# Overlapping the last part of the audio front end (magnitude, phase, reciprocal) with the first attention round, with front-end buffers placed anew in the shared SBUF area

A Trainium2 kernel in raw Bass, reviewed for correctness before it was run.

## The reference

~~~python
import numpy as np
import jax
import jax.numpy as jnp
def _softmax(x, axis=-1):
    return jax.nn.softmax(x, axis=axis)
def _gelu(x):
    return jax.nn.gelu(x, approximate=True)
def _silu(x):
    return jax.nn.silu(x)
def _sigmoid(x):
    return jax.nn.sigmoid(x)
def _layernorm(x, axis=-1, eps=1e-05):
    m = jnp.mean(x, axis=axis, keepdims=True)
    v = jnp.var(x, axis=axis, keepdims=True)
    return (x - m) / jnp.sqrt(v + eps)
def _scatter_add(tgt, idx, src, axis=0):
    return tgt.at[idx].add(src)
def _segment_sum(src, seg, n):
    return jax.ops.segment_sum(src, seg, n)
kernel_name = 'mk_audio_tower_d1_tok_audfeat512_r4_236433'
def setup_inputs(seed: int=0):
    np.random.seed(seed)
    _w = jnp.asarray
    def _rec_inputs():
        import jax
        import jax.numpy as jnp
        _rk = jax.random.key(seed)
        x = -0.0003702 + 0.999946 * jax.random.normal(jax.random.fold_in(_rk, 1), (16, 64, 750), jnp.float32)
        return x
    x = _rec_inputs()
    def _L0_tok_setup():
        import jax, jax.numpy as jnp
        import numpy as np
        PATCH_SIZE = 200
        EMBED_DIM = 128
        IN_FEATURES = 2 * (PATCH_SIZE // 2 + 1)
        HIDDEN = 4 * IN_FEATURES
        key = jax.random.key(seed)
        k_x, k_w1, k_b1, k_w2, k_b2 = jax.random.split(key, 5)
        scale1 = 1.0 / np.sqrt(IN_FEATURES)
        scale2 = 1.0 / np.sqrt(HIDDEN)
        return {'x': jax.random.normal(k_x, (64, 64, 1000), dtype=jnp.float32), 'w1': jax.random.normal(k_w1, (IN_FEATURES, HIDDEN), dtype=jnp.float32) * scale1, 'b1': jax.random.normal(k_b1, (HIDDEN,), dtype=jnp.float32) * scale1, 'w2': jax.random.normal(k_w2, (HIDDEN, EMBED_DIM), dtype=jnp.float32) * scale2, 'b2': jax.random.normal(k_b2, (EMBED_DIM,), dtype=jnp.float32) * scale2}
    _L0_tok_all = _L0_tok_setup()
    _L0_tok_in = {k: v for k, v in _L0_tok_all.items() if k in ('w1', 'b1', 'w2', 'b2')}
    del _L0_tok_all
    def _L0_attn_setup():
        import jax, jax.numpy as jnp
        import numpy as np
        HEADS = 8
        DIM_HEAD = 64
        SCALE = DIM_HEAD ** (-0.5)
        DIM = 128
        INNER = HEADS * DIM_HEAD
        def sparsemax(z):
            n = z.shape[-1]
            z_sorted = jnp.flip(jnp.sort(z, axis=-1), axis=-1)
            cssv = jnp.cumsum(z_sorted, axis=-1)
            r = jnp.arange(1, n + 1, dtype=z.dtype)
            support = 1.0 + r * z_sorted > cssv
            k = jnp.sum(support, axis=-1, keepdims=True)
            tau = (jnp.take_along_axis(cssv, k - 1, axis=-1) - 1.0) / k.astype(z.dtype)
            return jnp.maximum(z - tau, 0.0)
        key = jax.random.key(seed)
        k1, k2, k3, k4 = jax.random.split(key, 4)
        B, N = (2, 512)
        x = jax.random.normal(k1, (B, N, DIM), dtype=jnp.float32)
        W_qkv = jax.random.normal(k2, (DIM, 3 * INNER), dtype=jnp.float32) * DIM ** (-0.5)
        W_out = jax.random.normal(k3, (INNER, DIM), dtype=jnp.float32) * INNER ** (-0.5)
        b_out = jax.random.normal(k4, (DIM,), dtype=jnp.float32) * 0.02
        return {'x': x, 'W_qkv': W_qkv, 'W_out': W_out, 'b_out': b_out}
    _L0_attn_all = _L0_attn_setup()
    _L0_attn_in = {k: v for k, v in _L0_attn_all.items() if k in ('W_qkv', 'W_out', 'b_out')}
    del _L0_attn_all
    def _L0_ffn_setup():
        import jax, jax.numpy as jnp
        import numpy as np
        B, T, D = (4, 2048, 128)
        E, F, CAP = (8, 512, 1024)
        key = jax.random.key(seed)
        ks = jax.random.split(key, 6)
        s = 0.02
        return {'x': jax.random.normal(ks[0], (B, T, D), dtype=jnp.float32), 'Wr': jax.random.normal(ks[1], (D, E), dtype=jnp.float32) * s, 'W1': jax.random.normal(ks[2], (E, D, F), dtype=jnp.float32) * s, 'b1': jax.random.normal(ks[3], (E, F), dtype=jnp.float32) * s, 'W2': jax.random.normal(ks[4], (E, F, D), dtype=jnp.float32) * s, 'b2': jax.random.normal(ks[5], (E, D), dtype=jnp.float32) * s}
    _L0_ffn_all = _L0_ffn_setup()
    _L0_ffn_in = {k: v for k, v in _L0_ffn_all.items() if k in ('Wr', 'W1', 'b1', 'W2', 'b2')}
    del _L0_ffn_all
    return {'x': x, 'L0_tok_w1': _L0_tok_in['w1'], 'L0_tok_b1': _L0_tok_in['b1'], 'L0_tok_w2': _L0_tok_in['w2'], 'L0_tok_b2': _L0_tok_in['b2'], 'L0_attn_W_qkv': _L0_attn_in['W_qkv'], 'L0_attn_W_out': _L0_attn_in['W_out'], 'L0_attn_b_out': _L0_attn_in['b_out'], 'L0_ffn_Wr': _L0_ffn_in['Wr'], 'L0_ffn_W1': _L0_ffn_in['W1'], 'L0_ffn_b1': _L0_ffn_in['b1'], 'L0_ffn_W2': _L0_ffn_in['W2'], 'L0_ffn_b2': _L0_ffn_in['b2']}
def reference(x, L0_tok_w1, L0_tok_b1, L0_tok_w2, L0_tok_b2, L0_attn_W_qkv, L0_attn_W_out, L0_attn_b_out, L0_ffn_Wr, L0_ffn_W1, L0_ffn_b1, L0_ffn_W2, L0_ffn_b2):
    import jax
    import jax.numpy as jnp
    def _L0_tok_ref(x, w1, b1, w2, b2):
        import jax, jax.numpy as jnp
        import numpy as np
        PATCH_SIZE = 200
        EMBED_DIM = 128
        IN_FEATURES = 2 * (PATCH_SIZE // 2 + 1)
        HIDDEN = 4 * IN_FEATURES
        B, C, T = x.shape
        P = PATCH_SIZE
        pad = -T % P
        if pad:
            x = jnp.pad(x, ((0, 0), (0, 0), (0, pad)))
            T = T + pad
        S = T // P
        xp = x.reshape(B, C, S, P)
        fr = jnp.fft.rfft(xp, axis=-1)
        feats = jnp.concatenate([jnp.abs(fr), jnp.angle(fr)], axis=-1)
        h = jax.nn.gelu(feats @ w1 + b1, approximate=False)
        out = h @ w2 + b2
        return out.reshape(B, C * S, EMBED_DIM)
    def _L0_attn_ref(x, W_qkv, W_out, b_out):
        import jax, jax.numpy as jnp
        import numpy as np
        HEADS = 8
        DIM_HEAD = 64
        SCALE = DIM_HEAD ** (-0.5)
        DIM = 128
        INNER = HEADS * DIM_HEAD
        def sparsemax(z):
            n = z.shape[-1]
            z_sorted = jnp.flip(jnp.sort(z, axis=-1), axis=-1)
            cssv = jnp.cumsum(z_sorted, axis=-1)
            r = jnp.arange(1, n + 1, dtype=z.dtype)
            support = 1.0 + r * z_sorted > cssv
            k = jnp.sum(support, axis=-1, keepdims=True)
            tau = (jnp.take_along_axis(cssv, k - 1, axis=-1) - 1.0) / k.astype(z.dtype)
            return jnp.maximum(z - tau, 0.0)
        B, N, _ = x.shape
        qkv = x @ W_qkv
        q, k, v = jnp.split(qkv, 3, axis=-1)
        def to_heads(t):
            return t.reshape(B, N, HEADS, DIM_HEAD).transpose(0, 2, 1, 3)
        q, k, v = (to_heads(q), to_heads(k), to_heads(v))
        sim = jnp.einsum('bhid,bhjd->bhij', q, k) * SCALE
        attn = sparsemax(sim)
        out = jnp.einsum('bhij,bhjd->bhid', attn, v)
        out = out.transpose(0, 2, 1, 3).reshape(B, N, INNER)
        return out @ W_out + b_out
    def _L0_ffn_ref(x, Wr, W1, b1, W2, b2):
        import jax, jax.numpy as jnp
        import numpy as np
        B, T, D = (4, 2048, 128)
        E, F, CAP = (8, 512, 1024)
        Bb, Tt, Dd = x.shape
        N = Bb * Tt
        C = min(CAP, N)
        x_flat = x.reshape(N, Dd)
        logits = x_flat @ Wr
        probs = jax.nn.softmax(logits, axis=0)
        vals, idx = jax.lax.top_k(probs.T, C)
        selected = x_flat[idx]
        h = jax.nn.gelu(jnp.einsum('ecd,edf->ecf', selected, W1) + b1[:, None, :], approximate=False)
        out_e = jnp.einsum('ecf,efd->ecd', h, W2) + b2[:, None, :]
        weighted = vals[..., None] * out_e
        output = jnp.zeros_like(x_flat).at[idx.reshape(-1)].add(weighted.reshape(-1, Dd))
        return output.reshape(Bb, Tt, Dd)
    h = _L0_tok_ref(x, L0_tok_w1, L0_tok_b1, L0_tok_w2, L0_tok_b2)
    h = h + _L0_attn_ref(_layernorm(h, axis=-1), L0_attn_W_qkv, L0_attn_W_out, L0_attn_b_out)
    h = h + _L0_ffn_ref(_layernorm(h, axis=-1), L0_ffn_Wr, L0_ffn_W1, L0_ffn_b1, L0_ffn_W2, L0_ffn_b2)
    return h
_drawn_inputs = setup_inputs
def setup_inputs(seed=0):
    import zlib
    import numpy as np
    out = dict(_drawn_inputs(seed))
    spreads = {}
    factors = {'L0_tok_b1': 6.599,
     'L0_tok_b2': 8.0,
     'L0_attn_b_out': 8.0,
     'L0_ffn_Wr': 64.0,
     'L0_ffn_W1': 64.0,
     'L0_ffn_b1': 64.0,
     'L0_ffn_W2': 64.0,
     'L0_ffn_b2': 64.0}
    for name, (base, spread) in spreads.items():
        noise = np.random.default_rng([zlib.crc32(name.encode()), seed]).standard_normal(out[name].shape)
        drawn = base * np.exp(spread * noise) if base else spread * noise
        out[name] = jnp.asarray(drawn.astype(out[name].dtype))
    for name, factor in factors.items():
        out[name] = (out[name] * factor).astype(out[name].dtype)
    return out
~~~

## The kernel before

This version passed the check below.

Parts that the change does not touch are left out, as marked.

~~~python
import math
from contextlib import ExitStack
import numpy as np
import concourse.bass as bass
from concourse import mybir
ds = bass.ds
class Tally:
    def __init__(self, sem):
        self.sem, self.base, self.k = sem, 0, 0
    def up(self, n=1):
        self.k += n
        return self.base + self.k
    def now(self):
        return self.base + self.k
    def enter(self, i, start, per):
        self.start, self.per, self.outer = start, per, self.base + self.k
        self.base, self.k = self.outer + (i - start) * per, 0
    def leave(self, trips):
        assert self.k == self.per, (self.k, self.per)
        self.base, self.k = self.outer + trips * self.per, 0
class Counts:
    def __init__(self, sems):
        self.t = {n: Tally(s) for n, s in sems.items()}
    def up(self, name, n=1):
        return self.t[name].up(n)
    def job(self, s):
        return s, self.t[f"slot{s}"].up()
    def enter(self, i, start, per):
        self.loop = per
        for n, k in per.items():
            self.t[n].enter(i, start, k)
    def leave(self, trips):
        for n in self.loop:
            self.t[n].leave(trips)
PLAN = [("turn", 0), ("turn", 1), ("out", 1), ("score", 4), ("mix", 0), ("relu", 2), ("score", 5), ("mix", 1),
        ("relu", 3), ("emb", 0),
        ("turn", 2), ("turn", 3), ("score", 6), ("mix", 2), ("score", 7), ("mix", 3), ("hid", 0), ("col2", 0),
        ("col1", 0), ("relu", 4), ("qk", 0), ("qk", 1), ("relu", 5), ("qk", 2), ("qk", 3), ("v", 0), ("v", 1),
        ("turn", 4), ("turn", 5), ("next", 0), ("mix", 4), ("next", 1), ("relu", 6), ("mix", 5), ("logit", 0),
        ("out", 0), ("relu", 7), ("hid", 1),
        ("turn", 6), ("turn", 7), ("next", 2), ("mix", 6), ("next", 3), ("mix", 7), ("relu next", 0),
        ("hid", 2), ("relu next", 1), ("hid", 3)]
NO_JOB = ("mix", "relu", "relu next")
BEFORE = ("emb", "col1", "qk", "v", "next", "relu next")
AFTER = (("out", 1), ("col2", 0), ("logit", 0))
START = [("first", 0), ("first", 1), ("first", 2), ("first", 3), ("emb", 0), ("col1", 0), ("qk", 0), ("qk", 1),
         ("qk", 2), ("qk", 3), ("next", 0), ("next", 1), ("v", 0), ("v", 1), ("next", 2), ("next", 3),
         ("hid", 0), ("hid", 1), ("relu next", 0), ("hid", 2), ("relu next", 1), ("hid", 3)]
END = [("out", 1), ("col2", 0), ("logit", 0)]
STEPS = [("residual", 1), ("second norm", 0), ("largest", 2), ("thresholds", 2), ("embeddings", 0), ("settle", 2),
         ("first norm", 0), ("largest", 3), ("thresholds", 3), ("settle", 3), ("largest", 0), ("logits", 0),
         ("thresholds", 0), ("residual", 0), ("settle", 0), ("largest", 1), ("thresholds", 1), ("settle", 1)]
STEPS_BEFORE = ("embeddings", "first norm") + tuple((s, d) for s in ("largest", "thresholds", "settle") for d in (0, 1))
STEPS_AFTER = (("residual", 1), "second norm", "logits")
def steps(first, last):
    skip = (STEPS_AFTER if first else ()) + (STEPS_BEFORE if last else ())
    return [(step, n) for step, n in STEPS if step not in skip and (step, n) not in skip]
def walk(c, plan, skip=()):
    at = 0
    for kind, n in plan:
        job = None
        if kind not in NO_JOB:
            if kind not in skip and (kind, n) not in skip:
                job = c.job(at % 3)
            at += 1
        elif kind == "mix" and n % 4 == 0:
            c.heads = c.job(3)
        if kind not in skip and (kind, n) not in skip:
            yield kind, n, job
def per_round(rounds):
    n = {f"slot{s}": 0 for s in range(4)}
    at = 0
    for kind, k in PLAN:
        if kind not in NO_JOB:
            n[f"slot{at % 3}"] += rounds
            at += 1
        elif kind == "mix" and k % 4 == 0:
            n["slot3"] += rounds
    return n
def audio_tower(nc, x, tok_w1, tok_b1, tok_w2, tok_b2, w_qkv, w_out, b_out, w_r, e_w1, e_b1, e_w2, e_b2,
                cos_c, sin_c, out):
    f32, bf16, i32 = mybir.dt.float32, mybir.dt.bfloat16, mybir.dt.int32
    ALU, ACT, AX = mybir.AluOpType, mybir.ActivationFunctionType, mybir.AxisListType
    RMAX, RADD = bass.bass_isa.ReduceOp.max, bass.bass_isa.ReduceOp.add
    P = 128
    B, CH, T = x.shape
    PATCH = 200
    S = -(-T // PATCH)
    BINS = PATCH // 2 + 1
    HALF = PATCH // 2
    HID = tok_w1.shape[1]
    D = tok_w2.shape[1]
    MT = 7
    MW = -(-HID // MT)
    MS = [min(MW, HID - MW * m) for m in range(MT)]
    ROWS = B * CH
    PARTS = ROWS * S // 1024
    XT = ROWS // P
    NTOK = ROWS * S
    NT = NTOK // P
    G = NTOK // 512
    SEQ = NTOK // B
    HEADS, DH = 8, 64
    INNER = HEADS * DH
    E = w_r.shape[1]
    F = e_w1.shape[2]
    CAP = min(1024, NTOK)
    CT = CAP // P
    EPS = 1e-5
    TINY = 1e-36
    SIGN, PI_BITS = -2147483648, 0x40490FDB
    LOWEST = -3.0e38
    rows2 = nc.dram_tensor("rows2", (NTOK, D), f32, kind="Internal").ap()
    ctx = ExitStack()
    with ctx:
        def sb(name, shape, dt=f32):
            return ctx.enter_context(nc.sbuf_tensor(name, shape, dt))
        def carve(name, words):
            area = sb(name, [P, words])
            def stage():
                at = [0]
                def cut(shape, dt=f32):
                    n = math.prod(shape[1:]) * (1 if dt != bf16 else 0.5)
                    lo = at[0]
                    at[0] += int(n)
                    assert at[0] <= words, (name, at[0])
                    v = area[0:shape[0], lo:at[0]]
                    if dt != f32:
                        v = v.bitcast(dt)
                    if len(shape) == 2:
                        return v
                    if len(shape) == 3:
                        return v.rearrange("p (a b) -> p a b", b=shape[2])
                    return v.rearrange("p (a b c) -> p a b c", b=shape[2], c=shape[3])
                return cut
            return stage
        front = carve("front", 23552)
        back = carve("back", 3 * NTOK)
        cut = front()
        x_cur = cut([P, 2, S * PATCH])
        even = cut([P, 2 * S, BINS])
        odd = cut([P, 2 * S, HALF - 1])
        even_t = cut([BINS, 1024])
        odd_t = cut([HALF - 1, 1024])
        re = [cut([BINS, 1024]) for i in range(2)]
        im = [cut([BINS, 1024]) for i in range(2)]
        pi_im = cut([BINS, 1024])
        re_sq = cut([BINS, 1024])
        im_sq = cut([BINS, 1024])
        mag_sq = cut([BINS, 1024])
        den = cut([BINS, 1024])
        cosb = cut([BINS, BINS])
        sinb = cut([HALF - 1, BINS])
        cut = back()
        f_mag = cut([BINS, NTOK])
        f_ang = cut([BINS, NTOK])
        f_cor = cut([BINS, NTOK])
        w1m = sb("w1m", [BINS, HID])
        w1a = sb("w1a", [BINS, HID])
        b1c = sb("b1c", [MW, MT])
        w2t = sb("w2t", [MW, MT, D])
        b2b = sb("b2b", [P, D])
        bob = sb("bob", [P, D])
        wqkv = sb("wqkv", [P, 3 * INNER])
        wo = sb("wo", [P, INNER // P, D])
        wr = sb("wr", [P, E])
        h = sb("h", [P, NT, D])
        hid = sb("hid", [MW, MT, 512])
        stats = sb("stats", [P, 4, 6])
        mv = sb("mv", [P, 4, 2])
        var_eps = sb("var_eps", [P, 4])
# ... lines 172 to 175 left out
        xn2 = sb("xn2", [P, 4, D])
        cut = front()
        qk = [cut([P, 8, 512]) for i in range(2)]
        v_sb = [cut([P, 4, INNER]) for i in range(2)]
        NS = 4
# ... lines 181 to 187 left out
        x2_t = cut([P, 512])
        emb = sb("emb", [P, 512])
        xcur = sb("xcur", [P, 512])
        top = sb("top", [P, 8, 16])
# ... lines 192 to 209 left out
        BITS = 30
# ... lines 211 to 216 left out
        not_before = sb("not_before", [P, P])
        cut = front()
        pr = cut([P, E, NT])
        seg32 = cut([P, E, NT])
# ... lines 221 to 252 left out
        ps = [ctx.enter_context(nc.psum_tensor(f"ps{i}", [P, 1024], f32)) for i in range(4)]
        names = ["slot0", "slot1", "slot2", "slot3",
                 "full0", "full1", "full2", "full3",
                 "free0", "free1", "free2", "free3",
                 "x_in", "zero_ok", "basis_in", "tok_w_in", "att_w_in", "const", "fold", "fold_used", "re_ok", "im_ok", "sq_ok", "msq_ok",
                 "mag_ok", "den_ok", "ratio_ok", "atan_ok", "feat_ok", "ve_ok", "rstd_ok", "xn_ok",
                 "xn2_ok", "relu_ok", "tau_ok", "more_ok", "pool_held", "held", "anymore_ok", "rows_out",
                 "mx_in", "mx_ok", "ex_in", "ex_ok", "sm_in", "sm_ok", "pr_ok", "round_ok", "rest_ok", "vals_ok", "cnt_in", "rk_in", "hot_ok",
                 "slots_ok", "ew_in0", "ew_in1", "xg_in0", "xg_in1", "xg_used", "y_ok", "y_out", "y_free", "ew_used"]
        sems = {n: None if n.startswith("slot") and n[4:].isdigit() else ctx.enter_context(nc.semaphore(n))
# ... lines 263 to 279 left out
        def _(sp):
# ... lines 281 to 284 left out
            with sp.Fori(0, NTOK // 1024) as i:
                sp.wait_ge(sems["fold_used"], i + 1)
                sp.dma_start(x_cur[:, :, 0:T], xr[ds(i * (2 * P), 2 * P), :].rearrange("(t p) n -> p t n", p=P))\
                    .then_inc(sems["x_in"], 16)
            sp.dma_start(w1m[:, :], tok_w1[0:BINS, :]).then_inc(sems["tok_w_in"], 16)
            sp.dma_start(w1a[:, :], tok_w1[BINS:2 * BINS, :]).then_inc(sems["tok_w_in"], 16)
            for m in range(MT):
                sp.dma_start(w2t[0:MS[m], m, :], tok_w2[m * MW:m * MW + MS[m], :]).then_inc(sems["tok_w_in"], 16)
                sp.dma_start(b1c[0:MS[m], m:m + 1], tok_b1[m * MW:m * MW + MS[m]].rearrange("(p a) -> p a", a=1))\
                    .then_inc(sems["tok_w_in"], 16)
            sp.dma_start(b2b[:, :], tok_b2.partition_broadcast(P)).then_inc(sems["tok_w_in"], 16)
            sp.dma_start(bob[:, :], b_out.partition_broadcast(P)).then_inc(sems["tok_w_in"], 16)
            sp.dma_start(wqkv[:, :], w_qkv).then_inc(sems["att_w_in"], 16)
            sp.dma_start(wo[:, :, :], w_out.rearrange("(k p) d -> p k d", p=P)).then_inc(sems["att_w_in"], 16)
# ... lines 299 to 321 left out
        def _(g):
# ... lines 323 to 339 left out
            g.engine_nop().then_inc(sems["const"], 1)
            def power():
                g.wait_ge(sems["ve_ok"], c.up("ve_ok"))
                g.tensor_tensor(rstd[:, :], var_eps[:, :], minus_half[:, :], ALU.pow)\
                    .then_inc(sems["rstd_ok"], 1)
            def anymore(d):
                g.wait_ge(sems["more_ok"], c.up("more_ok"))
                g.sem_inc(sems["pool_held"], 1)
                g.partition_all_reduce(more_all[:, d % 2, :], more[:, d % 2, :], P, RMAX)\
                    .then_inc(sems["anymore_ok"], 1)
            def attention_round(first=False, last=False):
                for step, n in steps(first, last):
                    if step in ("first norm", "second norm"):
                        power()
                    elif step == "thresholds":
                        anymore(n)
            def squares(i):
                g.wait_ge(sems["re_ok"], i + 1)
                if i:
                    g.wait_ge(sems["msq_ok"], i)
                g.tensor_tensor(re_sq[:, :], re[i % 2][:, :], re[i % 2][:, :], ALU.mult)
                g.wait_ge(sems["im_ok"], i + 1)
                g.tensor_tensor(im_sq[:, :], im[i % 2][:, :], im[i % 2][:, :], ALU.mult)
                g.drain()
                g.engine_nop().then_inc(sems["sq_ok"], 1)
            squares(0)
            for i in range(PARTS):
                if i + 1 < PARTS:
                    squares(i + 1)
                g.wait_ge(sems["den_ok"], i + 1)
                g.tensor_tensor(f_ang[:, i * 1024:(i + 1) * 1024], im[i % 2][:, :], den[:, :], ALU.mult)\
                    .then_inc(sems["ratio_ok"], 1)
            power()
            anymore(0)
            anymore(1)
            attention_round(first=True)
            with g.Fori(0, G // 2 - 2) as r:
                c.enter(r, 0, {"ve_ok": 4, "more_ok": 8})
                for _ in range(2):
                    attention_round()
                c.leave(G // 2 - 2)
            for _ in range(2):
                attention_round()
            attention_round(last=True)
            power()
            g.wait_ge(sems["mx_in"], 1)
            g.partition_all_reduce(c8[1][:, :], c8[0][:, :], P, RMAX).then_inc(sems["mx_ok"], 1)
            g.wait_ge(sems["sm_in"], 1)
            g.partition_all_reduce(c8[3][:, :], c8[2][:, :], P, RADD).then_inc(sems["sm_ok"], 1)
            g.wait_ge(sems["ex_ok"], 1)
            g.tensor_copy(vals[:, :, :, 0], iota_r[:, 0:NT].unsqueeze(1).to_broadcast([P, E, NT]))
# ... lines 391 to 399 left out
            def gather(e, p):
# ... lines 401 to 403 left out
                for s in range(CT):
                    g.indirect_dma_start(xg[p][:, s, :], None, rows2[:, :],
                                         bass.IndirectOffsetOnAxis(ap=gather_at[p][:, s:s + 1], axis=0))\
                        .then_inc(sems[f"xg_in{p}"], 16)
            def scatter(e, p, first=False):
                g.wait_ge(sems["y_ok"], e + 1)
                if not first:
                    g.wait_ge(sems["y_out"], e * (16 * CT))
                g.sem_inc(sems["y_free"], 1)
# ... lines 413 to 419 left out
            gather(2, 0)
            scatter(0, 0, first=True)
            with g.Fori(0, (E - 4) // 2) as n:
                for p in range(2):
# ... lines 424 to 430 left out
        def _(a):
            c = Counts(sems)
            a.dma_start(cosb[:, :], cos_c).then_inc(sems["basis_in"], 16)
            a.dma_start(sinb[:, :], sin_c).then_inc(sems["basis_in"], 16)
            def filled(job):
                a.wait_ge(sems[f"full{job[0]}"], job[1])
            def empty(job, dst, cols, func=ACT.Copy, **kw):
                filled(job)
                s = job[0]
                a.activation(dst, ps[s][:, 0:cols], func, **kw).then_inc(sems[f"free{s}"], 1)
            def columns(i):
                for s, (k, dst) in enumerate(((BINS, even_t), (HALF - 1, odd_t))):
                    filled(c.job(s))
                    for t in range(2):
                        last = a.activation(
                            dst[:, t * 512:(t + 1) * 512].rearrange("k (r s) -> k s r", s=S),
                            ps[s][0:k, t * 512:(t + 1) * 512].rearrange("k (s r) -> k s r", s=S), ACT.Copy)
                    last.then_inc(sems[f"free{s}"], 1)
            def real_imaginary(i):
                if i > 1:
                    a.wait_ge(sems["ratio_ok"], i - 1)
                filled(c.job(2))
                a.activation(re[i % 2][:, :], ps[2][0:BINS, :], ACT.Copy).then_inc(sems["free2"], 1)
                a.drain().then_inc(sems["re_ok"], 1)
                filled(c.job(3))
                a.activation(im[i % 2][:, :], ps[3][0:BINS, :], ACT.Identity, bias=zero[0:BINS, :])\
                    .then_inc(sems["free3"], 1)
                a.drain().then_inc(sems["im_ok"], 1)
            def half_phase(groups):
                for t in groups:
                    a.wait_ge(sems["ratio_ok"], t // 2 + 1)
                    a.activation(f_ang[:, t * 512:(t + 1) * 512], f_ang[:, t * 512:(t + 1) * 512], ACT.Arctan)\
                        .then_inc(sems["atan_ok"], 1)
            a.wait_ge(sems["zero_ok"], 1)
            columns(0)
            real_imaginary(0)
            for i in range(PARTS):
                if i + 1 < PARTS:
                    columns(i + 1)
                a.wait_ge(sems["msq_ok"], i + 1)
                a.activation(f_mag[:, i * 1024:(i + 1) * 1024], mag_sq[:, :], ACT.Sqrt).then_inc(sems["mag_ok"], 1)
                if i + 1 < PARTS:
                    real_imaginary(i + 1)
            half_phase(range(2))
            a.wait_ge(sems["tok_w_in"], 16 * (4 + 2 * MT))
            def attention_round(t, p, plan=PLAN, skip=()):
                for kind, n, job in walk(c, plan, skip):
                    if kind in ("first", "hid"):
                        filled(job)
                        for m in range(2 * n, min(2 * n + 2, MT)):
                            last = a.activation(hid[0:MS[m], m, :], ps[job[0]][0:MS[m], m % 2 * 512:(m % 2 + 1) * 512],
                                                ACT.Gelu, bias=b1c[0:MS[m], m:m + 1])
                        last.then_inc(sems[f"free{job[0]}"], 1)
                    elif kind == "emb":
                        empty(job, emb[:, :], 512)
                        if type(t) is int and t < 0:
                            half_phase(range(2, G))
                    elif kind == "col1":
                        empty(job, xcur[:, :], 512)
                    elif kind == "col2":
                        empty(job, x2_t[:, :], 512)
                    elif kind == "qk":
                        empty(job, qk[1 - p][:, 2 * n:2 * n + 2, :].rearrange("p a n -> p (a n)"), 1024,
                              scale=DH ** -0.5 if n < 2 else 1.0)
                    elif kind == "v":
                        empty(job, v_sb[1 - p][:, 2 * n:2 * n + 2, :].rearrange("p a n -> p (a n)"), 1024)
                    elif kind in ("score", "next"):
                        empty(job, sc[n % NS][:, :, :].rearrange("p a n -> p (a n)"), 1024)
                    elif kind in ("relu", "relu next"):
                        a.wait_ge(sems["tau_ok"], (t + 1 if kind == "relu next" else t) * 4 + (n // 2 + 1))
                        for r in range(4):
                            a.activation(prob[n % NS][:, r, :], sc[n % NS][:, r, :], ACT.Relu,
                                         bias=minus_tau[:, n // 2 % 2, n % 2 * 4 + r:n % 2 * 4 + r + 1])
                        a.drain().then_inc(sems["relu_ok"], 1)
                    elif kind == "turn":
                        empty(job, prob_t[n % 2][:, :, :].rearrange("p a n -> p (a n)"), 1024)
                    elif kind == "mix" and n % 4 == 3:
                        empty(c.heads, o_t[:, :, :].rearrange("p a n -> p (a n)"), 1024)
            attention_round(-1, 1, START)
            attention_round(0, 0, skip=AFTER)
            with a.Fori(0, G // 2 - 2) as r:
# ... lines 512 to 515 left out
            attention_round(G - 3, 1)
            attention_round(G - 2, 0, skip=("hid",))
            attention_round(G - 1, 1, skip=("hid",) + BEFORE)
            attention_round(G, 0, END)
            a.wait_ge(sems["ex_in"], 1)
# ... lines 521 to 547 left out
        def _(t_):
# ... lines 549 to 561 left out
            with t_.Fori(0, NTOK // 1024) as i:
                c.enter(i, 0, {"fold": 2} | {f"slot{s}": 1 for s in range(4)})
                jobs = [c.job(s) for s in range(4)]
                for s, (src, k) in enumerate(((even, BINS), (odd, HALF - 1))):
                    t_.wait_ge(sems["fold"], c.up("fold"))
                    o = slot(jobs[s])
                    for q in range(2 * S):
                        last = nc.tensor.transpose(o[0:k, q * P:(q + 1) * P], src[:, q, :], ident[:, :])
                    done(jobs[s], last)
                t_.wait_ge(sems["basis_in"], 32)
                for s, basis, cols in ((2, cosb, even_t), (3, sinb, odd_t)):
                    emptied(jobs[s - 2])
                    o = slot(jobs[s])
                    for q in range(2):
                        last = mm(o[0:BINS, q * 512:(q + 1) * 512], basis[:, :], cols[:, q * 512:(q + 1) * 512],
                                  start=True, stop=True)
                    done(jobs[s], last)
                c.leave(NTOK // 1024)
            def attention_round(t, p, plan=PLAN, skip=()):
                c.hidden = {s: (s, c.t[f"slot{s}"].now()) for s in range(3)}
                qkv, turned, heads = [], {}, {1: (3, c.t["slot3"].now())}
                for kind, n, job in walk(c, plan, skip):
                    if kind in ("first", "hid"):
                        g = t + 1 if kind == "first" else t + 2
                        if n == 0:
                            t_.wait_ge(sems["feat_ok"], g + 1)
                        o = slot(job)
                        if kind == "first":
                            c.hidden[job[0]] = job
                        for m in range(2 * n, min(2 * n + 2, MT)):
                            for w, f in ((w1m, f_mag), (w1a, f_ang)):
                                last = mm(o[0:MS[m], m % 2 * 512:(m % 2 + 1) * 512], w[:, m * MW:m * MW + MS[m]],
                                          f[:, ds(g * 512, 512)], start=(w is w1m), stop=(w is w1a))
                        done(job, last)
                    elif kind == "emb":
                        o = slot(job)
                        for gelu in c.hidden.values():
                            emptied(gelu)
                        for j in range(4):
                            for m in range(MT):
                                last = mm(o[:, j * D:(j + 1) * D], hid[0:MS[m], m, j * P:(j + 1) * P],
                                          w2t[0:MS[m], m, :], start=(m == 0), stop=(m == MT - 1))
                        done(job, last)
                    elif kind in ("col1", "col2"):
                        src, ok, g = (xn, "xn_ok", t + 2) if kind == "col1" else (xn2, "xn2_ok", t)
                        t_.wait_ge(sems[ok], g)
                        o = slot(job)
                        for j in range(4):
                            last = nc.tensor.transpose(o[:, j * P:(j + 1) * P], src[:, j, :], ident[:, :])
                        done(job, last)
                        if kind == "col1":
                            columns = job
                        else:
                            columns2 = job
                    elif kind == "qk":
                        if n == 0:
                            emptied(columns)
# ... lines 619 to 681 left out
                    elif kind == "logit":
# ... lines 683 to 687 left out
                        done(job, last)
            t_.wait_ge(sems["tok_w_in"], 16 * (4 + 2 * MT))
            t_.wait_ge(sems["att_w_in"], 48)
            attention_round(-1, 1, START)
# ... lines 692 to 733 left out
            def expert_hidden(n, p):
                t_.wait_ge(sems[f"ew_in{p}"], (n + 1) * 64)
                emptied((2, c.t["slot2"].now()))
                t_.sem_inc(sems["xg_used"], 1)
                jobs = []
                for m in range(F // P):
                    jobs.append(c.job(m % 2))
                    o = slot(jobs[-1])
                    for q in range(CAP // 512):
                        last = mm(o[:, q * 512:(q + 1) * 512], ew1[p][:, m * P:(m + 1) * P],
                                  xg_t[:, q * 512:(q + 1) * 512], start=True, stop=True)
                    done(jobs[-1], last)
                return jobs
            def expert_out(p, hidden):
                for job in hidden:
# ... lines 749 to 772 left out
        def _(v):
# ... lines 774 to 786 left out
            v.drain().then_inc(sems["zero_ok"], 1)
            def fold(i):
                xv = x_cur[:, :, :].rearrange("p t (s n) -> p (t s) n", n=PATCH)
                if i:
                    for s in range(2):
                        v.wait_ge(sems[f"full{s}"], i)
                v.wait_ge(sems["x_in"], (i + 1) * 16)
                v.tensor_copy(even[:, :, 0:BINS:HALF], xv[:, :, 0:BINS:HALF])
                v.tensor_tensor(even[:, :, 1:HALF], xv[:, :, 1:HALF], xv[:, :, PATCH - 1:HALF:-1], ALU.add)\
                    .then_inc(sems["fold"], 1)
                v.tensor_tensor(odd[:, :, :], xv[:, :, 1:HALF], xv[:, :, PATCH - 1:HALF:-1], ALU.subtract)\
                    .then_inc(sems["fold"], 1)
                v.drain().then_inc(sems["fold_used"], 1)
            def features(groups):
                for t in groups:
                    v.wait_ge(sems["atan_ok"], t + 1)
                    fa = f_ang[:, t * 512:(t + 1) * 512]
                    v.scalar_tensor_tensor(fa, fa, 2.0, f_cor[:, t * 512:(t + 1) * 512], ALU.mult, ALU.add)\
                        .then_inc(sems["feat_ok"], 1)
            def phases(i):
# ... lines 807 to 810 left out
                v.wait_ge(sems["im_ok"], i + 1)
                v.tensor_scalar(pi_im[:, :].bitcast(i32), m[:, :].bitcast(i32), SIGN, PI_BITS,
                                ALU.bitwise_and, ALU.bitwise_or)
                v.drain()
                v.wait_ge(sems["re_ok"], i + 1)
                v.scalar_tensor_tensor(f_cor[:, part], r[:, :], 0.0, pi_im[:, :], ALU.is_lt, ALU.mult)
                v.wait_ge(sems["sq_ok"], i + 1)
                v.scalar_tensor_tensor(mag_sq[:, :], re_sq[:, :], TINY, im_sq[:, :], ALU.add, ALU.add)\
                    .then_inc(sems["msq_ok"], 1)
                if i + 2 < PARTS:
                    fold(i + 2)
                v.wait_ge(sems["mag_ok"], i + 1)
                if i:
                    v.wait_ge(sems["ratio_ok"], i)
                v.scalar_tensor_tensor(den[:, :].bitcast(i32), r[:, :].bitcast(i32), SIGN,
                                       f_mag[:, part].bitcast(i32), ALU.bitwise_and, ALU.bitwise_or)
                v.drain()
                v.tensor_tensor(den[:, :], den[:, :], r[:, :], ALU.add)
                if i + 1 == PARTS:
                    features(range(1))
                v.drain()
                v.reciprocal(den[:, :], den[:, :]).then_inc(sems["den_ok"], 1)
            fold(0)
            fold(1)
            for i in range(PARTS):
                phases(i)
            features(range(1, 2))
            v.wait_ge(sems["tok_w_in"], 16 * (4 + 2 * MT))
            def largest(d, jobs):
                for u in range(2):
                    emptied(jobs[u])
                v.sem_inc(sems["held"], 1)
                v.drain()
                for r in range(8):
                    v.max(top[:, r, 0:8], sc[(2 * d + r // 4) % NS][:, r % 4, :])
            def thresholds(d):
                q = d % 2
                v.drain()
                for r in range(8):
                    v.match_replace(sc2[:, r, :], top[:, r, 0:8], sc[(2 * d + r // 4) % NS][:, r % 4, :], LOWEST)
                v.drain()
                for r in range(8):
                    v.max(top[:, r, 8:16], sc2[:, r, :])
                v.drain()
                v.tensor_tensor_scan(csum[:, :, :].rearrange("p r n -> p (r n)"),
                                     seg16[:, :, :].rearrange("p r n -> p (r n)"),
# ... lines 857 to 894 left out
            def again(d, u, depth):
                newton(d, u)
                with v.If(v.value_load(go[0:1, 0:1], min_val=0, max_val=1) > 0):
                    if depth:
                        again(d, u, depth - 1)
                    else:
                        with v.Fori(0, 24):
                            with v.If(v.value_load(go[0:1, 0:1], min_val=0, max_val=1) > 0):
# ... lines 903 to 913 left out
            def attention_round(t, skip=()):
                jobs = {(k, n): job for k, n, job in walk(c, PLAN, skip)}
                for step, n in steps(("out", 1) not in jobs, ("emb", 0) not in jobs):
                    if step == "largest":
                        kind, u = ("next", 2 * n) if n < 2 else ("score", 2 * n)
                        largest(n, [jobs[kind, u], jobs[kind, u + 1]])
                    elif step == "thresholds":
                        thresholds(n)
                    elif step == "settle":
                        settle(n)
                    elif step == "residual":
                        residual(jobs["out", n], t - n, n)
                    elif step == "second norm":
                        second_norm(t - 1)
                    elif step == "embeddings":
                        embeddings(jobs["emb", 0], t + 1)
                    elif step == "first norm":
                        first_norm(t + 1)
                    elif step == "logits":
                        logits(jobs["logit", 0], t - 1)
            def residual(job, t, b):
                o = filled(job)
                tiles = h[:, ds(t * 4 + 2 * b, 2), :]
                free(job, v.tensor_tensor(tiles, tiles, o[:, 0:2 * D].rearrange("p (j d) -> p j d", d=D), ALU.add))
            def embeddings(job, t):
                tiles = h[:, ds(t * 4, 4), :]
                emptied(job)
                v.sem_inc(sems["held"], 1)
                v.tensor_tensor(tiles, emb[:, :].rearrange("p (j d) -> p j d", d=D),
                                b2b[:, :].unsqueeze(1).to_broadcast([P, 4, D]), ALU.add)
            def first_norm(t):
                tiles = h[:, ds(t * 4, 4), :]
                layernorm(v, c, tiles, xn).then_inc(sems["xn_ok"], 1)
                v.drain()
                v.tensor_tensor(tiles, tiles, bob[:, :].unsqueeze(1).to_broadcast([P, 4, D]), ALU.add)
            def second_norm(t):
                v.wait_ge(sems["rows_out"], t * 16 + 1)
                v.sem_inc(sems["held"], 1)
                layernorm(v, c, h[:, ds(t * 4, 4), :], xn2).then_inc(sems["xn2_ok"], 1)
            def logits(job, t):
                free(job, v.tensor_copy(lg[:, :, ds(t * 4, 4)].rearrange("p e j -> p j e"),
                                        filled(job)[:, 0:4 * E].rearrange("p (j e) -> p j e", e=E)))
            jobs = {(k, n): job for k, n, job in walk(c, START)}
            embeddings(jobs["emb", 0], 0)
            first_norm(0)
            features(range(2, G))
            largest(0, [jobs["next", 0], jobs["next", 1]])
            thresholds(0)
            settle(0)
            largest(1, [jobs["next", 2], jobs["next", 3]])
            thresholds(1)
            settle(1)
            attention_round(0, AFTER)
            with v.Fori(0, G // 2 - 2) as r:
                c.enter(r, 0, per_round(2) | {"rstd_ok": 4, "anymore_ok": 8})
                attention_round(r * 2 + 1)
                attention_round(r * 2 + 2)
                c.leave(G // 2 - 2)
            attention_round(G - 3)
            attention_round(G - 2, ("hid",))
            attention_round(G - 1, ("hid",) + BEFORE)
            jobs = {(k, n): job for k, n, job in walk(c, END)}
            residual(jobs["out", 1], G - 1, 1)
            second_norm(G - 1)
            logits(jobs["logit", 0], G - 1)
            def over_tokens(m):
                return m[:, :].unsqueeze(2).to_broadcast([P, E, NT])
            def flat(m):
                return m[:, :, :].rearrange("p e j -> p (e j)")
            v.drain()
            v.tensor_reduce(c8[0][:, :], lg[:, :, :], AX.X, ALU.max).then_inc(sems["mx_in"], 1)
# ... lines 985 to 1043 left out
            v.tensor_scalar(lo_i[:, :, :], rank_i[:, :, :], P - 1, None, ALU.bitwise_and)
            v.tensor_scalar(hi_i[:, :, :], rank_i[:, :, :], int(math.log2(P)), None, ALU.logical_shift_right)
            v.drain()
            v.wait_ge(sems["vals_ok"], 1)
            v.sem_inc(sems["held"], 1)
            def one_hots(e):
# ... lines 1050 to 1063 left out
                v.drain().then_inc(sems["hot_ok"], 1)
            def slots(n, p, first=False):
                e = n * 2 + p
                job = c.job(3)
# ... lines 1068 to 1072 left out
                v.tensor_copy(slot_i[:, ds(e, 1), :].rearrange("p e s -> p (e s)"), slot_f[:, :])
                if not first:
                    v.wait_ge(sems[f"xg_in{p}"], n * (16 * CT))
                v.tensor_copy(gather_at[p][:, :], slot_f[:, :])
# ... lines 1077 to 1111 left out
_INS = ['x', 'L0_tok_w1', 'L0_tok_b1', 'L0_tok_w2', 'L0_tok_b2', 'L0_attn_W_qkv', 'L0_attn_W_out', 'L0_attn_b_out',
        'L0_ffn_Wr', 'L0_ffn_W1', 'L0_ffn_b1', 'L0_ffn_W2', 'L0_ffn_b2']
_OUT = ((16, 256, 128), 'float32')
# ... lines 1115 to 1121 left out
def build(nc, shapes):
    args = [nc.dram_tensor(f"in_{n}_dram", shape, dt, kind="ExternalInput").ap() for n, shape, dt in shapes]
    cosines, sines = spectrum_bases()
    cos_c = nc.dram_tensor("cosines", cosines.shape, mybir.dt.float32, kind="ExternalInput").ap()
    sin_c = nc.dram_tensor("sines", sines.shape, mybir.dt.float32, kind="ExternalInput").ap()
    out = nc.dram_tensor("out_0_dram", _OUT[0], mybir.dt.float32, kind="ExternalOutput").ap()
# ... lines 1128 to 1144 left out
~~~

## The change

The change starts the first group's hidden layer, embedding and first norm before the fourth spectrum part is finished, so that TensorE and the other engines do not idle through the tail of the feature work. Arctan passes are spread over the part loop and the START plan through `half_phases`, and the last square root becomes a START entry, `("magnitudes", 3)`. VectorE computes the first embedding and norm inside `phases(3)`, ahead of the last reciprocal, and GpSimd runs `power()` before the last ratio. `re`, `im`, `pi_im`, `mag_sq` and `den` move to the top of `front`, so the early attention buffers can be written while those five are still live.

~~~diff
--- before.py
+++ after.py
@@ -39,14 +39,15 @@
         ("turn", 4), ("turn", 5), ("next", 0), ("mix", 4), ("next", 1), ("relu", 6), ("mix", 5), ("logit", 0),
         ("out", 0), ("relu", 7), ("hid", 1),
         ("turn", 6), ("turn", 7), ("next", 2), ("mix", 6), ("next", 3), ("mix", 7), ("relu next", 0),
         ("hid", 2), ("relu next", 1), ("hid", 3)]
-NO_JOB = ("mix", "relu", "relu next")
+NO_JOB = ("mix", "relu", "relu next", "magnitudes", "half phases")
 BEFORE = ("emb", "col1", "qk", "v", "next", "relu next")
 AFTER = (("out", 1), ("col2", 0), ("logit", 0))
-START = [("first", 0), ("first", 1), ("first", 2), ("first", 3), ("emb", 0), ("col1", 0), ("qk", 0), ("qk", 1),
-         ("qk", 2), ("qk", 3), ("next", 0), ("next", 1), ("v", 0), ("v", 1), ("next", 2), ("next", 3),
-         ("hid", 0), ("hid", 1), ("relu next", 0), ("hid", 2), ("relu next", 1), ("hid", 3)]
+START = [("first", 0), ("first", 1), ("first", 2), ("first", 3), ("magnitudes", 3), ("emb", 0), ("col1", 0),
+         ("qk", 0), ("qk", 1), ("qk", 2), ("qk", 3), ("next", 0), ("next", 1), ("v", 0), ("v", 1), ("next", 2),
+         ("next", 3), ("hid", 0), ("half phases", 2), ("half phases", 3), ("hid", 1), ("relu next", 0), ("hid", 2),
+         ("relu next", 1), ("hid", 3)]
 END = [("out", 1), ("col2", 0), ("logit", 0)]
 STEPS = [("residual", 1), ("second norm", 0), ("largest", 2), ("thresholds", 2), ("embeddings", 0), ("settle", 2),
          ("first norm", 0), ("largest", 3), ("thresholds", 3), ("settle", 3), ("largest", 0), ("logits", 0),
          ("thresholds", 0), ("residual", 0), ("settle", 0), ("largest", 1), ("thresholds", 1), ("settle", 1)]
@@ -116,10 +117,10 @@
         def sb(name, shape, dt=f32):
             return ctx.enter_context(nc.sbuf_tensor(name, shape, dt))
         def carve(name, words):
             area = sb(name, [P, words])
-            def stage():
-                at = [0]
+            def stage(start=0):
+                at = [start]
                 def cut(shape, dt=f32):
                     n = math.prod(shape[1:]) * (1 if dt != bf16 else 0.5)
                     lo = at[0]
                     at[0] += int(n)
@@ -141,17 +142,18 @@
         even = cut([P, 2 * S, BINS])
         odd = cut([P, 2 * S, HALF - 1])
         even_t = cut([BINS, 1024])
         odd_t = cut([HALF - 1, 1024])
+        re_sq = cut([BINS, 1024])
+        im_sq = cut([BINS, 1024])
+        cosb = cut([BINS, BINS])
+        sinb = cut([HALF - 1, BINS])
+        cut = front(16384)
         re = [cut([BINS, 1024]) for i in range(2)]
         im = [cut([BINS, 1024]) for i in range(2)]
         pi_im = cut([BINS, 1024])
-        re_sq = cut([BINS, 1024])
-        im_sq = cut([BINS, 1024])
         mag_sq = cut([BINS, 1024])
         den = cut([BINS, 1024])
-        cosb = cut([BINS, BINS])
-        sinb = cut([HALF - 1, BINS])
         cut = back()
         f_mag = cut([BINS, NTOK])
         f_ang = cut([BINS, NTOK])
         f_cor = cut([BINS, NTOK])
@@ -365,12 +367,13 @@
             squares(0)
             for i in range(PARTS):
                 if i + 1 < PARTS:
                     squares(i + 1)
+                else:
+                    power()
                 g.wait_ge(sems["den_ok"], i + 1)
                 g.tensor_tensor(f_ang[:, i * 1024:(i + 1) * 1024], im[i % 2][:, :], den[:, :], ALU.mult)\
                     .then_inc(sems["ratio_ok"], 1)
-            power()
             anymore(0)
             anymore(1)
             attention_round(first=True)
             with g.Fori(0, G // 2 - 2) as r:
@@ -455,24 +458,25 @@
                 filled(c.job(3))
                 a.activation(im[i % 2][:, :], ps[3][0:BINS, :], ACT.Identity, bias=zero[0:BINS, :])\
                     .then_inc(sems["free3"], 1)
                 a.drain().then_inc(sems["im_ok"], 1)
-            def half_phase(groups):
-                for t in groups:
-                    a.wait_ge(sems["ratio_ok"], t // 2 + 1)
+            def magnitudes(i):
+                a.wait_ge(sems["msq_ok"], i + 1)
+                a.activation(f_mag[:, i * 1024:(i + 1) * 1024], mag_sq[:, :], ACT.Sqrt).then_inc(sems["mag_ok"], 1)
+            def half_phases(i):
+                a.wait_ge(sems["ratio_ok"], i + 1)
+                for t in (2 * i, 2 * i + 1):
                     a.activation(f_ang[:, t * 512:(t + 1) * 512], f_ang[:, t * 512:(t + 1) * 512], ACT.Arctan)\
                         .then_inc(sems["atan_ok"], 1)
             a.wait_ge(sems["zero_ok"], 1)
             columns(0)
             real_imaginary(0)
-            for i in range(PARTS):
-                if i + 1 < PARTS:
-                    columns(i + 1)
-                a.wait_ge(sems["msq_ok"], i + 1)
-                a.activation(f_mag[:, i * 1024:(i + 1) * 1024], mag_sq[:, :], ACT.Sqrt).then_inc(sems["mag_ok"], 1)
-                if i + 1 < PARTS:
-                    real_imaginary(i + 1)
-            half_phase(range(2))
+            for i in range(PARTS - 1):
+                columns(i + 1)
+                magnitudes(i)
+                real_imaginary(i + 1)
+                if i:
+                    half_phases(i - 1)
             a.wait_ge(sems["tok_w_in"], 16 * (4 + 2 * MT))
             def attention_round(t, p, plan=PLAN, skip=()):
                 for kind, n, job in walk(c, plan, skip):
                     if kind in ("first", "hid"):
@@ -482,10 +486,12 @@
                                                 ACT.Gelu, bias=b1c[0:MS[m], m:m + 1])
                         last.then_inc(sems[f"free{job[0]}"], 1)
                     elif kind == "emb":
                         empty(job, emb[:, :], 512)
-                        if type(t) is int and t < 0:
-                            half_phase(range(2, G))
+                    elif kind == "magnitudes":
+                        magnitudes(n)
+                    elif kind == "half phases":
+                        half_phases(n)
                     elif kind == "col1":
                         empty(job, xcur[:, :], 512)
                     elif kind == "col2":
                         empty(job, x2_t[:, :], 512)
@@ -825,18 +831,17 @@
                 v.scalar_tensor_tensor(den[:, :].bitcast(i32), r[:, :].bitcast(i32), SIGN,
                                        f_mag[:, part].bitcast(i32), ALU.bitwise_and, ALU.bitwise_or)
                 v.drain()
                 v.tensor_tensor(den[:, :], den[:, :], r[:, :], ALU.add)
+                if i > 1:
+                    features(range(2 * i - 4, 2 * i - 2))
                 if i + 1 == PARTS:
-                    features(range(1))
+                    v.wait_ge(sems["tok_w_in"], 16 * (4 + 2 * MT))
+                    c.start = {(k, n): job for k, n, job in walk(c, START)}
+                    embeddings(c.start["emb", 0], 0)
+                    first_norm(0)
                 v.drain()
                 v.reciprocal(den[:, :], den[:, :]).then_inc(sems["den_ok"], 1)
-            fold(0)
-            fold(1)
-            for i in range(PARTS):
-                phases(i)
-            features(range(1, 2))
-            v.wait_ge(sems["tok_w_in"], 16 * (4 + 2 * MT))
             def largest(d, jobs):
                 for u in range(2):
                     emptied(jobs[u])
                 v.sem_inc(sems["held"], 1)
@@ -952,18 +957,20 @@
                 layernorm(v, c, h[:, ds(t * 4, 4), :], xn2).then_inc(sems["xn2_ok"], 1)
             def logits(job, t):
                 free(job, v.tensor_copy(lg[:, :, ds(t * 4, 4)].rearrange("p e j -> p j e"),
                                         filled(job)[:, 0:4 * E].rearrange("p (j e) -> p j e", e=E)))
-            jobs = {(k, n): job for k, n, job in walk(c, START)}
-            embeddings(jobs["emb", 0], 0)
-            first_norm(0)
-            features(range(2, G))
+            fold(0)
+            fold(1)
+            for i in range(PARTS):
+                phases(i)
+            jobs = c.start
             largest(0, [jobs["next", 0], jobs["next", 1]])
             thresholds(0)
             settle(0)
             largest(1, [jobs["next", 2], jobs["next", 3]])
             thresholds(1)
             settle(1)
+            features(range(G - 4, G))
             attention_round(0, AFTER)
             with v.Fori(0, G // 2 - 2) as r:
                 c.enter(r, 0, per_round(2) | {"rstd_ok": 4, "anymore_ok": 8})
                 attention_round(r * 2 + 1)
~~~

## The check

The check is the build for the chip, then a run in the instruction-level simulator with its race detector on. The run must end, and the outputs must be finite and agree with the reference within bounds. The ways it can end:

A. it passes
B. a data race: two accesses to the same memory (SBUF, PSUM or DRAM) that nothing orders, a PSUM bank conflict among them
C. a semaphore race: a wait that different increments can meet, or an increment or clear that is not ordered with a wait and can change what the wait sees
D. deadlock or hang: instructions wait on each other for ever, whether the build finds the cycle, the simulator stops, or the run times out
E. NaN or inf turns up in an output or on the way
F. wrong values: finite, but they differ from the reference by more than the check allows
G. a read of memory that was never written or still holds another tile's data, or an access out of bounds
H. the build refuses the kernel: no space, an operand or instruction that the hardware rules do not allow, or a check of the builder such as low-precision accumulation
I. the chip stops the program with an error

## The review, before the run

Sizes: PARTS = 4, G = 8, NTOK = 4096. Each part feeds two groups.

**Cycles between engines (highest structural risk).** The last part is now tied to START.
- VectorE in `phases(3)` needs `mag_ok` 4. ScalarE gives it at `("magnitudes", 3)`, after four "first" jobs.
- TensorE's "first" needs `feat_ok` 1. That comes from `features(range(0, 2))` in `phases(2)`, before `phases(3)` starts.
- Those features need `atan_ok` 2. It comes from `half_phases(0)`, after `real_imaginary(2)`, which needs only `ratio_ok` 1.
- `features(range(2, 4))` needs `atan_ok` 4 from `half_phases(1)`, the last step before START. That needs `ratio_ok` 2.
- `embeddings` waits for ScalarE's "emb", which follows `magnitudes(3)`. That needs `msq_ok` 4, issued earlier in `phases(3)`.
- `first_norm` needs `power()`, which GpSimd now runs before waiting for `den_ok` 4. Left after the loop, it would have closed a cycle.
- "half phases" 3 needs `ratio_ok` 4, which follows the reciprocal. "next" and "v" precede it on ScalarE, and VectorE's `largest` needs only those.

No cycle found.

**Counts.**
- `atan_ok`: 4 × 2 = 8.
- `feat_ok`: 2 + 2 + 4 = 8.
- "hid" in START needs 2; rounds 0 and 1 need 3 and 4, available from `phases(3)`. Round 2 needs 5, from `features(range(G - 4, G))`, placed before `attention_round(0, AFTER)`.
- `NO_JOB` holds both new kinds, so `at % 3` slot assignment is unchanged on every engine.
- VectorE walks START once, into `c.start`, and uses no slot jobs in between.
- The first `ve_ok`/`rstd_ok` pair stays first on both sides.

**Layout.** The low half ends at 7498 words. The high half takes 7 × 1024 from 16384 and ends at exactly 23552, so the assertion holds.

**Early writes to low `front`.**
- START writes `qk[0]` (0–4096) over `x_cur`, `even`, `odd` and part of `even_t`. All are finished through `full2`/`full3` and the `xn_ok` chain.
- `v_sb[0]` (8192–10240) is empty in the new first stage.
- `sc`, four 1024-word tiles presumably directly after `v_sb`, fills 12288–16384 and stays below `re`.
- `re_sq` and `im_sq` lie under `qk[1]`, first written in round 0. VectorE read them before `msq_ok` 4, which ScalarE waited for.

**High `front`, the place to trust least.** After the reciprocal, GpSimd still reads `im[1]` (19456–20480) and `den` (22528–23552) for ratio 3.
- ScalarE's "relu next" and "turn" come after its wait on `ratio_ok` 4.
- VectorE goes straight to `largest(0)` and `thresholds(0)`, which write `sc2` (2048 words) with no wait on GpSimd's ratio. `anymore_ok` arrives only after that.
- The declaration of `sc2` is not shown. Summing the visible tensors leaves too little SBUF for it outside `front`.
- Directly after `sc` it would occupy 16384–18432, exactly `re`. That is dead: GpSimd's squares are covered by `sq_ok`, and VectorE's own reads are drained. This is the natural order.
- Placed over `im[1]` or `den`, it would be an unordered write.

**Other reuse.**
- `den` is rewritten only after `ratio_ok` i.
- `mag_sq` is rewritten only after the preceding `mag_ok`.
- `re`/`im` are rewritten after `ratio_ok` i−1.
- The `den` add and its reciprocal still have `v.drain()` between them; features and the norm touch other memory.
- `f_cor` was written before `features` reads it, with `v.drain()` between.

**Weights.** `b2b` and `bob` are guarded by the `tok_w_in` wait moved into `phases(3)`. ScalarE and TensorE keep theirs.

**Numerics and build.** Arithmetic per element is unchanged; only order moves. `phases` refers to later closures, but is called after they are defined. Existing if-chains already ignore kinds that no branch names.

A 70%, B 17%, C 2%, D 4%, E 1%, F 3%, G 1%, H 1%, I 1%

Forecast: A

## The result

The version passed the check.

## An earlier try

An earlier version of this change failed with a data race:

~~~text
RaceCondition: Single-core race (core 0)
WRITE(front) without proper synchronization with prior op READ(front) which is Pool instruction #49, but this WRITE is only synchronized with Pool instructions through #48.
Prior Instruction I-233 :  PL TensorTensor wait:S[den_ok]>=4 out=[dt.float32@back_set+7168:[[12288, 101], [1, 1024]]] in=[dt.float32@front_set+8320:[[23552, 101], [1, 1024]], dt.float32@front_set+13440:[[23552, 101], [1, 1024]]] op=AluOpType.mult  update:S[ratio_ok]++1
Current Instruction I-820 : ACT Activation wait:S[full2]>=8 out=[dt.float32@front_set+13312:[[23552, 128], [1, 1024]]] in=[dt.float32@ps2_set:[[1024, 128], [1, 1024]], 0, 1, 0] func=ActivationFunctionType.Copy  update:S[free2]++1
~~~

From that version to this one:

~~~diff
--- before.py
+++ after.py
@@ -39,20 +39,20 @@
         ("turn", 4), ("turn", 5), ("next", 0), ("mix", 4), ("next", 1), ("relu", 6), ("mix", 5), ("logit", 0),
         ("out", 0), ("relu", 7), ("hid", 1),
         ("turn", 6), ("turn", 7), ("next", 2), ("mix", 6), ("next", 3), ("mix", 7), ("relu next", 0),
         ("hid", 2), ("relu next", 1), ("hid", 3)]
 NO_JOB = ("mix", "relu", "relu next", "magnitudes", "half phases")
 BEFORE = ("emb", "col1", "qk", "v", "next", "relu next")
 AFTER = (("out", 1), ("col2", 0), ("logit", 0))
 START = [("first", 0), ("first", 1), ("first", 2), ("first", 3), ("magnitudes", 3), ("emb", 0), ("col1", 0),
          ("qk", 0), ("qk", 1), ("qk", 2), ("qk", 3), ("next", 0), ("next", 1), ("v", 0), ("v", 1), ("next", 2),
-         ("next", 3), ("hid", 0), ("half phases", 2), ("hid", 1), ("relu next", 0), ("hid", 2), ("relu next", 1),
-         ("half phases", 3), ("hid", 3)]
+         ("next", 3), ("hid", 0), ("half phases", 2), ("half phases", 3), ("hid", 1), ("relu next", 0), ("hid", 2),
+         ("relu next", 1), ("hid", 3)]
 END = [("out", 1), ("col2", 0), ("logit", 0)]
 STEPS = [("residual", 1), ("second norm", 0), ("largest", 2), ("thresholds", 2), ("embeddings", 0), ("settle", 2),
          ("first norm", 0), ("largest", 3), ("thresholds", 3), ("settle", 3), ("largest", 0), ("logits", 0),
          ("thresholds", 0), ("residual", 0), ("settle", 0), ("largest", 1), ("thresholds", 1), ("settle", 1)]
 STEPS_BEFORE = ("embeddings", "first norm") + tuple((s, d) for s in ("largest", "thresholds", "settle") for d in (0, 1))
 STEPS_AFTER = (("residual", 1), "second norm", "logits")
 def steps(first, last):
     skip = (STEPS_AFTER if first else ()) + (STEPS_BEFORE if last else ())
     return [(step, n) for step, n in STEPS if step not in skip and (step, n) not in skip]
@@ -112,20 +112,20 @@
     SIGN, PI_BITS = -2147483648, 0x40490FDB
     LOWEST = -3.0e38
     rows2 = nc.dram_tensor("rows2", (NTOK, D), f32, kind="Internal").ap()
     ctx = ExitStack()
     with ctx:
         def sb(name, shape, dt=f32):
             return ctx.enter_context(nc.sbuf_tensor(name, shape, dt))
         def carve(name, words):
             area = sb(name, [P, words])
-            def stage():
-                at = [0]
+            def stage(start=0):
+                at = [start]
                 def cut(shape, dt=f32):
                     n = math.prod(shape[1:]) * (1 if dt != bf16 else 0.5)
                     lo = at[0]
                     at[0] += int(n)
                     assert at[0] <= words, (name, at[0])
                     v = area[0:shape[0], lo:at[0]]
                     if dt != f32:
                         v = v.bitcast(dt)
                     if len(shape) == 2:
@@ -137,27 +137,28 @@
             return stage
         front = carve("front", 23552)
         back = carve("back", 3 * NTOK)
         cut = front()
         x_cur = cut([P, 2, S * PATCH])
         even = cut([P, 2 * S, BINS])
         odd = cut([P, 2 * S, HALF - 1])
         even_t = cut([BINS, 1024])
         odd_t = cut([HALF - 1, 1024])
+        re_sq = cut([BINS, 1024])
+        im_sq = cut([BINS, 1024])
+        cosb = cut([BINS, BINS])
+        sinb = cut([HALF - 1, BINS])
+        cut = front(16384)
         re = [cut([BINS, 1024]) for i in range(2)]
         im = [cut([BINS, 1024]) for i in range(2)]
         pi_im = cut([BINS, 1024])
-        re_sq = cut([BINS, 1024])
-        im_sq = cut([BINS, 1024])
         mag_sq = cut([BINS, 1024])
         den = cut([BINS, 1024])
-        cosb = cut([BINS, BINS])
-        sinb = cut([HALF - 1, BINS])
         cut = back()
         f_mag = cut([BINS, NTOK])
         f_ang = cut([BINS, NTOK])
         f_cor = cut([BINS, NTOK])
         w1m = sb("w1m", [BINS, HID])
         w1a = sb("w1a", [BINS, HID])
         b1c = sb("b1c", [MW, MT])
         w2t = sb("w2t", [MW, MT, D])
         b2b = sb("b2b", [P, D])
~~~

## Why

**The risk.** Before the change, ScalarE ran `half_phase(range(2, G))` at "emb". That waited for `ratio_ok` 4 before any attention tile in `front` was written. The change moves this wait behind "qk", "next", "v" and the first "hid". Every START write ahead of it must now avoid what GpSimd's last ratio reads, `im[i % 2][:, :]` and `den[:, :]`, or be ordered some other way.

**What the earlier try shows.** It kept the old layout, which put `im[1]` at 8320 and `den` at 13440–14464. These are the two inputs in the tool message.
- Slot 2 has four jobs in the part loop. In START it then takes ("first", 2), ("col1", 0), ("qk", 2) and ("next", 1). So `wait:S[full2]>=8` is ("next", 1), which writes `sc[1]`.
- `qk` takes 8192 words and `v_sb` 4096, so `sc` starts at 12288 and `sc[1]` is 13312–14336, the address printed. It overlaps `den` from 13440 on.
- The ScalarE write was ordered with Pool only through #48, while the ratio is #49.
- `v_sb[0]`, at 8192–10240, also covered the old `im[1]`. The message does not report that pair.

**Why this version holds.** `cut = front(16384)` puts `re`, `im`, `pi_im`, `mag_sq` and `den` at 16384–23552, so `im[1]` is 19456–20480 and `den` 22528–23552. The low part of the first stage ends at 7498.
- In START, ScalarE's writes to `front` ahead of the wait go to `qk[0]` (0–4096), `sc` (12288–16384) and `v_sb[0]` (8192–10240).
- `sc` and `v_sb[0]` fall in the gap between the two halves.
- `qk[0]` covers `x_cur`, `even`, `odd` and part of `even_t`. Their last use precedes the `xn_ok` and slot-2/3 results that "qk" depends on.
- `re_sq` and `im_sq` (5248–7296) lie under `qk[1]`, which is first written in round 0. VectorE has read them before `msq_ok` 4.
- A start a few hundred words below 16384 would bring `sc[3]` over `re`. A start above it would fail `assert at[0] <= words`. Neither was run.

**The second edit.** ("half phases", 3) now stands before ("relu next", 0), so `a.wait_ge(sems["ratio_ok"], i + 1)` precedes ScalarE's writes to `prob`. The two edits were made together and the earlier run reports one race. It is therefore not settled whether this move was needed as well.

**No cycle.** In VectorE's code `first_norm(0)` stands before the last `v.reciprocal`, and the norm takes its result from GpSimd's `power()`. In GpSimd's code `power()` now stands before `g.wait_ge(sems["den_ok"], i + 1)` of the last trip. Left after the loop, `power()` would have stood behind the `den_ok` wait: GpSimd would wait for the reciprocal while VectorE, still ahead of it, waited for `power()` (not run).

**Counts.** `half_phases` runs for 0 and 1 in the part loop and for 2 and 3 in START, so `atan_ok` reaches 8. `features` gives 2 in `phases(2)`, 2 in `phases(3)` and 4 after `settle(1)`. The "hid" of START, rounds 0 and 1 need `feat_ok` 2, 3 and 4; round 2 needs 5. Both new kinds are in `NO_JOB`, so `at % 3` gives the same slot on every engine.

**Not settled.** The declarations of `sc2`, `prob` and `prob_t` are left out. That VectorE's `sc2` writes meet nothing unordered rests on the pass with the race detector on, not on an address.

## On a chip

The Trainium skill page "ScalarE: Activation LUTs" describes the chip's `Sqrt`, `Arctan` and `Gelu` as table approximations, with a loose error budget for sqrt. Whether the overlap saves time is open, since nothing shown measures it.

## The review in hindsight

The forecast was right. The steps that decided it were the layout arithmetic ("The high half takes 7 × 1024 from 16384 and ends at exactly 23552"), the placing of `sc` at 12288–16384 below `re`, and the remark that "relu next" follows ScalarE's wait on `ratio_ok` 4. The review also picked out GpSimd's last read of `im[1]` and `den` as the place to trust least. Those are the two inputs of the Pool instruction in the earlier try's race. It found as well that `power()` left after the loop would close a cycle.

One argument does not hold as written: "Summing the visible tensors leaves too little SBUF for it outside `front`." The printed declarations add up to about 50,200 words. The Trainium skill page "SBUF — State Buffer" gives about 208 KiB usable per partition, some 53,200 words. About 3,000 remain, and `sc2` needs 2048 if it is fp32. Tensors whose declarations are left out may use up the rest, but the visible sum does not show it. The placing of `sc2` was thus a guess, and the 17% left on B was a fair price for it.

## What to carry to other kernels

When a change moves a wait later to gain overlap, list every read and write that used to stand behind the wait and now stands before it. Compare word ranges, stage by stage, with the buffers the awaited instruction still reads or writes. In an area carved twice, separate the ranges, keep the wait ahead of the write, or see that the write is ordered some other way; the earlier try, with `sc[1]` over `den`, did none of these. When work of one engine moves ahead of a signal, check that the helper it needs on another engine stands before that engine's wait for the same signal.
